# A change to a kernel

A Trainium2 kernel in Tile. Each change is traced through the code before it is run; then its result is given, and at the end why.

## The inputs

From the reference program:

~~~python
kernel_name = 'mk_adj_ffn_d2_adj_256_b86f90'
~~~

The reference program's inputs, by name, type and shape:

~~~text
x: float32 [128, 64, 256]
adj: float32 [128, 64, 64]
L0_gnn_gamma: float32 [256]
L0_gnn_beta: float32 [256]
L0_gnn_W_self: float32 [256, 256]
L0_gnn_W_neigh: float32 [256, 256]
L0_ffn_W1: float32 [256, 1024]
L0_ffn_b1: float32 [1024]
L0_ffn_Wg: float32 [1024, 8]
L0_ffn_bg: float32 [8]
L0_ffn_Wd: float32 [8, 1024, 256]
L0_ffn_bd: float32 [8, 256]
L1_gnn_W: float32 [256, 256]
L1_gnn_a: float32 [512, 1]
L1_gnn_gamma: float32 [256]
L1_gnn_beta: float32 [256]
L1_ffn_W_gat: float32 [256, 16]
L1_ffn_att_src: float32 [4, 4]
L1_ffn_att_dst: float32 [4, 4]
L1_ffn_b_gat: float32 [16]
L1_ffn_ln_gamma: float32 [16]
L1_ffn_ln_beta: float32 [16]
L1_ffn_W1: float32 [4, 256, 512]
L1_ffn_b1: float32 [4, 512]
L1_ffn_W2: float32 [4, 512, 256]
L1_ffn_b2: float32 [4, 256]
L1_ffn_edge_index: int32 [2, 1048576]
~~~

## The kernel

This version passes the check below. Parts that the changes do not touch are left out, as marked.

~~~python
import struct
from contextlib import ExitStack
from itertools import islice
import concourse.bass as bass
import concourse.tile as tile
from concourse import mybir
from concourse.masks import make_identity
from concourse._compat import with_exitstack
F32 = mybir.dt.float32
I32 = mybir.dt.int32
U32 = mybir.dt.uint32
U8 = mybir.dt.uint8
U16 = mybir.dt.uint16
# ... lines 14 to 17 left out
PSUM = bass.MemoryType.PSUM
DRAM = bass.MemoryType.DRAM
P = 128
NT = 64
N = P * NT
D = 256
GR = 4
PART = 2
FIRST, SECOND, COMBINE, TABLES = 2 * PART, 2 * PART + 1, 3 * PART + 1, 4 * PART + 2
RING = COMBINE - SECOND + 1
NG = NT // GR
# ... lines 29 to 35 stand in the diff
NEG = -9000000000000000.0
HALVES = (slice(0, 64), slice(64, 128))
HEADS = 4
NEXP = 4
HC = HEADS * NEXP
CH = HEADS + HC
# ... lines 42 to 46 left out
INNER = KEY + N
# ... lines 48 to 51 left out
KEPT = CHUNK // WIN * ROUNDS * 8 + MORE * 8
FIRSTS = 16
INNERS = 184
NB = 16
HB = NT // NB
ET = 9
LIST = NB * ET
PL = 24
NPC = 3
# ... lines 61 to 70 left out
def kernel_body(
    ctx: ExitStack,
# ... lines 73 to 101 left out
):
    nc = tc.nc
    V, S = nc.vector, nc.scalar
    FD = f0_w1.shape[1]
    NH = FD // P
    E0 = f0_wg.shape[1]
# ... lines 108 to 115 left out
    def spread(pool, ap, n, name, queue=nc.gpsimd):
# ... lines 117 to 119 left out
    const = ctx.enter_context(tc.tile_pool(name="const", bufs=1, reuse_waits="tile"))
# ... lines 121 to 123 left out
    ident = const.tile([P, P], F32, name="ident")
    make_identity(nc, ident)
# ... lines 126 to 134 left out
    def moments(raw, sm, df, var):
        V.tensor_tensor(sm, raw[:, :, :, 1], raw[:, :, :, 4], ALU.add)
        V.tensor_tensor(df, raw[:, :, :, 1], raw[:, :, :, 4], ALU.subtract)
# ... lines 138 to 148 left out
    n_slots = n_chunks * KEPT
    n_firsts = n_chunks * (CHUNK // WIN) * FIRSTS
    n_extra = -(-(INNERS + NB * PL) // PER)
    n_chunk = CHUNK // PER + 1
# ... lines 153 to 159 stand in the diff
    sums = const.tile([P, 2 * NT], F32, name="cnt")
    cnt, row_y = sums[:, 0:NT], sums[:, NT:].bitcast(I32)
    elt = dram.tile([NB, ET * P], BF16, name="elt")
    rest = const.tile([P, n_chunks + 2], F32, name="rest")
# ... lines 164 to 177 left out
        def tile(self, shape, dtype, name):
            views = self.views[name]
            self.at[name] += 1
            view = views[self.at[name] % len(views)]
            if len(shape) == 4:
                return view.rearrange("p (j n e) -> p j n e", n=shape[2], e=2)
            return view
    sorted_keys = {}
    facs = {}
    def factors_of(raw, eps, work, fac):
# ... lines 188 to 197 left out
        return last.ins
    class Keys:
        def __init__(self, pool):
            self.slots = pool.tile([P, n_slots], F32, name="slots")
            self.iota = []
            for n, name in ((P, "iota_l"), (NT, "iota_h")):
# ... lines 204 to 207 left out
                self.iota.append(wi)
            self.before = pool.tile([P, P], BF16, name="before")
# ... lines 210 to 271 left out
        def count(self, cs, hk, ps):
            first, end = cs[0] * KEPT, (cs[-1] + 1) * KEPT
# ... lines 274 to 386 left out
            V.tensor_copy(sorted_keys["pieces"][:, :, :, 0], some)
            V.tensor_scalar(some, bits, 13, 255, ALU.logical_shift_right, ALU.bitwise_and)
            V.tensor_copy(sorted_keys["pieces"][:, :, :, 1], some)
# ... lines 390 to 395 left out
            V.tensor_copy(sorted_keys["pieces"][:, :, :, 2], some)
    late = ctx.enter_context(ExitStack())
    with tc.tile_pool(name="w0", bufs=1, reuse_waits="tile") as w0, tc.tile_pool(name="kp", bufs=1, reuse_waits="tile") as kp:
        w1 = w0.tile([P, 2, FD], F32, name="w1")
# ... lines 400 to 407 left out
        sel = w0.tile([P, E0], F32, name="sel")
# ... lines 409 to 413 left out
        for h, to in zip(HALVES, spread_pos):
# ... lines 415 to 419 left out
        order = w0.tile([P, E0], F32, name="order")
        for e in range(E0):
            V.memset(order[:, e : e + 1], float(E0 - e))
        pos = w0.tile([P, NT], I32, name="pos")
        with tc.tile_pool(name="bg1", bufs=1, reuse_waits="tile") as bg1, tc.tile_pool(
            name="psg0", bufs=1, space=PSUM, reuse_waits="tile"
        ) as psg0:
            keys = Keys(kp)
            def hidden(zT, hTs):
                for q in range(NH):
                    hT = bh.tile([P, GR * P], F32, name="hT")
# ... lines 431 to 439 left out
            with tc.tile_pool(name="b2", bufs=1, reuse_waits="tile") as b2, tc.tile_pool(
                name="bh", bufs=NH + 2, reuse_waits="tile"
            ) as bh, tc.tile_pool(name="bg2", bufs=2, reuse_waits="tile") as bg2, tc.tile_pool(
                name="psb", bufs=2, space=PSUM
            ) as psb, tc.tile_pool(name="psa", bufs=3, space=PSUM) as psa, tc.tile_pool(
                name="kc", bufs=1, reuse_waits="tile"
            ) as keys.work:
# ... lines 447 to 494 left out
                M = PART * GR
                fac = bg1.tile([P, n_parts + 2, 4, M], F32, name="fac")
                shift = bg1.tile([P, n_parts + 2, 2, M], F32, name="shift")
                found = {}
                def next_found(i):
                    found[i] = bg2.tile([P, 2, M, 6], F32, name="raw"), bg2.tile([P, 2, M], F32, name="deg")
# ... lines 501 to 536 left out
                def graph(g):
# ... lines 538 to 559 left out
                        tx = psb.tile([P, GR * P], F32, name="tz")
# ... lines 561 to 566 left out
                    tb = psb.tile([P, GR * P], F32, name="tz")
# ... lines 568 to 572 left out
                    for n in range(GR + 1):
                        if n < GR:
# ... lines 575 to 584 left out
                            S.activation(us, pre[:, D : 2 * D], AF.Copy, scale=f[:, 3, m + n : m + n + 1])
                            pres[n] = pre, us
                            yield
                        if n:
                            k = n - 1
                            pre, us = pres.pop(k)
# ... lines 591 to 598 left out
                            S.activation(sp[:, k, :], pre[:, 0:D], AF.Abs)
# ... lines 600 to 602 left out
                    S.activation(sp, sp, AF.Exp, scale=-1.0)
                    S.activation(sp, sp, AF.Ln, bias=ones_col)
                    yield
                    V.tensor_tensor(x[:, tsl, :], x[:, tsl, :], sp, ALU.add)
                    raw = found[i + 1][0]
# ... lines 608 to 610 left out
                before = keys.before
# ... lines 612 to 614 left out
                for e in range(E0):
                    V.memset(base[:, e : e + 1], float(e * N))
# ... lines 617 to 628 left out
                V.tensor_copy(e_of_row, of_row)
                own_e = bg1.tile([P, E0], F32, name="own_e")
                V.tensor_scalar(own_e, iota_s[:, 0:E0], e_of_row, None, ALU.is_equal)
                none = bg1.tile([P, P], F32, name="none")
# ... lines 633 to 640 stand in the diff
                def gated(g):
                    i, m = g // PART + 2, g % PART * GR
                    zT = b2.tile([P, 2, GR * P], F32, name="zT")
                    zs = []
                    with tc.issue_after(gelus[-3]) if gelus else ExitStack():
                        for k in range(GR):
                            z = b2.tile([P, D], F32, name=f"z{k}")
                            S.activation(
# ... lines 649 to 654 left out
                            zs.append(z)
                    yield
                    for c in range(2):
                        tz = psb.tile([P, GR * P], F32, name="tz")
                        for k in range(GR):
                            nc.tensor.transpose(tz[:, k * P : k * P + P], zs[k][:, c * P : c * P + P], ident)
# ... lines 661 to 669 stand in the diff
                        j = q % 4
                        nc.tensor.matmul(
                            p4[32 * j : 32 * j + 32, :], wg[:, q, :], hTs[q], start=(q < 4), stop=(q >= NH - 4)
# ... lines 673 to 678 stand in the diff
                        nc.tensor.matmul(pl[:, k, :], l4[:, k * P : k * P + P], sel, start=True, stop=True)
                    yield
                    pr = bg2.tile([P, GR, E0], F32, name="pr")
                    m = bg2.tile([P, GR], F32, name="m")
                    V.tensor_reduce(m, pl, AX.X, ALU.max)
                    V.tensor_tensor(pr, pl, m.unsqueeze(2).to_broadcast([P, GR, E0]), ALU.subtract)
                    S.activation(pr, pr, AF.Exp)
# ... lines 686 to 702 left out
                    nc.tensor.matmul(pk, before, top.rearrange("p k e -> p (k e)"), start=True, stop=False)
# ... lines 704 to 711 left out
                    )
                    V.tensor_tensor(rk, rk, top, ALU.mult)
                    V.tensor_reduce(m, rk, AX.X, ALU.add)
                    V.tensor_copy(pos[:, GR * g : GR * g + GR], m)
# ... lines 716 to 729 stand in the diff
                    for v in of:
                        yield from v
                gone = fac[:, 0:6].rearrange("p i f m -> p (i f m)")
                n_early = gone[:, 0 : 2 * E0].rearrange("p (i e) -> p i e", e=E0)
                early_e = gone[0:1, 2 * E0 : 2 * E0 + EARLY].bitcast(I32)
                early_row = gone[0:1, 2 * E0 + EARLY : 2 * E0 + 2 * EARLY].bitcast(I32)
                why = "there are E0 experts, and no tile of theirs is past the last"
                def early_table():
                    used = 2 * E0 + 2 * EARLY
# ... lines 739 to 743 left out
                    past = take(EARLY * E0).rearrange("p (s e) -> p s e", e=E0)
                    es, cs = take(EARLY), take(EARLY)
                    pe = psg0.tile([P, GR * P], F32, name="ms")[:, 0:E0]
                    nc.tensor.matmul(pe, ones, run[:, NG - PART, 0, :], start=True, stop=True)
# ... lines 748 to 754 left out
                    V.tensor_scalar(so_far, so_far, float(EARLY), None, ALU.min)
                    V.memset(n_early[:, 1, 0:1], 0.0)
                    V.tensor_copy(n_early[:, 1, 1:], so_far[:, 0 : E0 - 1])
                    V.tensor_tensor(n_early[:, 0, :], so_far, n_early[:, 1, :], ALU.subtract)
                    yield
                    nth = iota_s[:, 0:EARLY]
                    V.tensor_tensor(
                        past,
                        nth.unsqueeze(2).to_broadcast([P, EARLY, E0]),
                        so_far.unsqueeze(1).to_broadcast([P, EARLY, E0]),
# ... lines 765 to 769 left out
                    V.tensor_tensor(past, past, n_early[:, 0:1, :].to_broadcast([P, EARLY, E0]), ALU.mult)
                    V.tensor_reduce(cs, past, AX.X, ALU.add)
                    V.tensor_tensor(cs, nth, cs, ALU.subtract)
                    V.scalar_tensor_tensor(cs, es, float(N // P), cs, ALU.mult, ALU.add)
                    V.tensor_scalar(early_row, cs[0:1, :], float(P), None, ALU.mult)
                    yield
                def early_slots():
                    _, rows_at = nc.values_load_multi_w_load_instructions(
                        early_row,
                        engines=(mybir.EngineType.SP,),
                        min_val=0,
                        max_val=E0 * N - P,
                        skip_runtime_bounds_check_because=why,
                    )
                    _, ex = nc.values_load_multi_w_load_instructions(
                        early_e,
                        engines=(mybir.EngineType.SP, mybir.EngineType.PE),
                        min_val=0,
# ... lines 788 to 821 stand in the diff
                            )
                        y = y_last if t == EARLY - 1 else b2.tile([P, D], F32, name=f"z{t % 2}")
                        V.tensor_tensor(y, py, bd, ALU.add)
                        queue = nc.sync if t < EARLY - 2 else nc.gpsimd
                        queue.dma_start(yrows[(NSLOT + t) * P : (NSLOT + t + 1) * P, :], y)
                        yield
                next_found(-1)
                for _ in look(0, -1):
# ... lines 830 to 832 left out
                for _ in look(1, 0):
                    pass
                chunks = iter(range(n_chunks))
                zeros = iter(range(0, (NSLOT + EARLY) * P, 8 * P))
                for i in range(n_parts + 2):
# ... lines 838 to 845 left out
                    if i < n_parts + 1:
                        streams.append((factors(), 6))
                    gs = range(PART * i, PART * i + PART)
                    if i < n_parts:
                        streams.append((chain(*map(graph, gs)), 15 * PART))
                    if i >= 2:
                        streams.append((chain(*(gated(g - 2 * PART) for g in gs)), 17 * PART))
                    if i == 1:
# ... lines 854 to 863 stand in the diff
                            for at in islice(zeros, 2):
                                nc.sync.dma_start(
                                    yrows[at : at + 8 * P, :].rearrange("(p r) (k f) -> p (r k) f", r=8, f=P),
                                    none.unsqueeze(1).to_broadcast([P, 8 * D // P, P]),
                                )
                    cs = [next(chunks) for _ in range((0, 1, 2, 2, 2, 3, 3, 3, 0, 0)[i])]
                    if cs:
                        streams.append((chain(*map(keys.collect, cs)), 8 * len(cs)))
# ... lines 872 to 883 left out
                    if i >= n_parts:
                        n = COUNTED * (KEPT // HE) * 3 // 8
                        streams.append((islice(counts, n), n))
                    if i == n_parts + 1:
                        streams.append((early_table(), 8))
# ... lines 889 to 892 left out
                def slot_tables():
                    flat1 = w1.rearrange("p c f -> p (c f)")
                    used = 0
                    def part(shape, dtype, name):
# ... lines 897 to 902 left out
                        t = flat1[0 : shape[0], used - -(-words // 8) * 8 :][:, 0:words]
# ... lines 904 to 924 left out
                    by_e = part([P, 3, E0], F32, "by_e")
# ... lines 926 to 944 left out
                    end = part([P, E0], F32, "end")
# ... lines 946 to 981 left out
                    V.scalar_tensor_tensor(slot_row[0:1, :], of[0], float(N), table[:, 0, :], ALU.mult, ALU.add)
                    unused = part([1, NSLOT], F32, "unused")
                    V.tensor_scalar(unused, iota_s[0:1, :], float(EARLY), None, ALU.add)
                    V.scalar_tensor_tensor(
                        unused, unused, end[0:1, E0 - 1 : E0], unused, ALU.is_ge, ALU.mult
# ... lines 987 to 989 left out
                    V.tensor_scalar(more_slots, end[:, E0 - 1 : E0], float(SURE), None, ALU.is_gt)
# ... lines 991 to 995 left out
                    V.tensor_tensor(up, at, final[:, 0, :], ALU.subtract)
                    posf = part([P, NT], F32, "posf")
                    V.tensor_copy(posf, pos)
                    move = part([P, NT], F32, "move")
                    to_early, to_late, top = (part([P, E0], F32, f"j{i}") for i in range(3))
                    V.tensor_tensor(to_late, final[:, 1, :], n_early[:, 1, :], ALU.subtract)
# ... lines 1002 to 1004 left out
                    V.tensor_tensor(to_early[:, 1:], n_early[:, 1, 1:], final[:, 1, 0 : E0 - 1], ALU.subtract)
                    V.tensor_scalar(to_early, to_early, float(P), float(NSLOT * P - N), ALU.mult, ALU.add)
                    V.tensor_tensor(to_early[:, 1:], to_early[:, 1:], up[:, 0 : E0 - 1], ALU.subtract)
                    V.tensor_scalar(row_y, posf, float(NSLOT * P), None, ALU.add)
                    for e in range(E0):
                        for edge, by in ((base, to_early), (top, to_late), (at, up)):
                            if e or by is not to_early:
                                V.tensor_scalar(
                                    move, posf, edge[:, e : e + 1], by[:, e : e + 1], ALU.is_ge, ALU.mult
# ... lines 1014 to 1020 stand in the diff
                    next(counts, None)
                    next(counts, None)
                for of in (tables, counts):
                    for _ in of:
                        pass
        keep = ctx.enter_context(tc.tile_pool(name="keep", bufs=1, side="right", reuse_waits="tile"))
        sorted_keys["pieces"] = keep.tile([P, NB, PL, NPC], BF16, name="pieces")
        for name in ("row", "tile"):
            sorted_keys[name] = keep.tile([P, NB, PL], BF16, name=f"key_{name}")
# ... lines 1030 to 1039 stand in the diff
                keys.psum, psl = pool("psp", 1, space=PSUM), pool("psl", 1, space=PSUM)
                steps = keys.finish(bm)
                counts = keys.count(range(COUNTED, n_chunks), HK, psl.tile([P, NT], F32, name="cnt_ps"))
                stores, gathers = [], []
                def apart(made, others):
                    for other in others:
                        tc.declare_no_dep(made.ins, other, reason="no two touch the same row")
                def back_first():
                    held = []
                    def add():
                        t, y = held.pop()
                        i, part = t % (PART * GR), t // (PART * GR)
# ... lines 1052 to 1054 left out
                        if i == PART * GR - 1 and part in facs:
                            facs["last"] = factors_of(raw, None, [m[:, None, :] for m in mfs], facs[part])
                    for t in range(BACKED * GR):
                        while done < t + E0 - 1:
                            yield
                        y = be.tile([P, D], F32, name="yearly")
                        got = nc.gpsimd.indirect_dma_start(
# ... lines 1062 to 1068 stand in the diff
                        held.append((t, y))
                        yield
# ... lines 1071 to 1077 stand in the diff
                            _, at = nc.values_load_multi_w_load_instructions(
                                slot_row[0:1, ssl],
                                engines=(mybir.EngineType.SP,),
                                min_val=0,
                                max_val=E0 * N - P,
                                skip_runtime_bounds_check_because=why,
# ... lines 1084 to 1131 stand in the diff
                wgat = c0.tile([P, 2, 32], F32, name="wgat")
                V.memset(wgat, 0.0)
                def weights():
                    nc.sync.dma_start(wx[:, :, 1 : D + 1], g1_w.rearrange("(c p) f -> p c f", p=P))
                    nc.sync.dma_start(wgat[:, :, HEADS:CH], f1_wgat.rearrange("(c p) f -> p c f", p=P))
                    v = c0.tile([P, 2], F32, name="v")
                    for i in range(2):
                        a = bs.tile([P, D], F32, name="bd")
                        nc.sync.dma_start(a, g1_a.rearrange("(i f) o -> i (f o)", i=2)[i : i + 1].to_broadcast([P, D]))
                        yield
                        for c in range(2):
                            pd = bs.tile([P, D], F32, name="y")
# ... lines 1144 to 1146 left out
                    for a, at in ((f1_asrc, 0), (f1_adst, CH)):
                        att = bs.tile([P, D], F32, name="bd")[:, 0:HC]
                        nc.sync.dma_start(att, row(a.rearrange("h c -> (h c)")).to_broadcast([P, HC]))
                        yield
                        pd = bs.tile([P, D], F32, name="y")[:, 0 : 2 * HC].rearrange("p (w c) -> p w c", w=2)
# ... lines 1152 to 1156 left out
                raws1 = [c0.tile([P, 1, PART * GR, 6], F32, name=f"raw_{i}") for i in range(BACKED // PART)]
                for i in range(FIRST // PART):
                    facs[i] = c0.tile([P, 3, 1, PART * GR], F32, name=f"fac_{i}")
                mfs = [c0.tile([P, PART * GR], F32, name=f"mf_{i}") for i in range(5)]
                more, back_early, last = weights(), back_first(), None
                for t, unit in enumerate(slots(0, SURE - EARLY)):
                    done = t
                    with tc.issue_after(last) if last is not None else ExitStack():
# ... lines 1165 to 1167 left out
                    if t >= SURE - EARLY - 8:
                        next(more, None)
                    last = unit
                for of in (steps, counts, more, back_early):
                    for _ in of:
                        pass
                of_keys.close()
                with tc.If(n_more > 0, preferred_fallthrough_block=False):
                    for _ in slots(SURE - EARLY, NSLOT - EARLY):
                        pass
    wp = ctx.enter_context(tc.tile_pool(name="w1p", bufs=1, reuse_waits="tile"))
    w1 = wp.tile([P, NEXP, 2, F1], F32, name="w1")
    w2 = wp.tile([P, NEXP, NH1, D], F32, name="w2")
    b1 = wp.tile([P, NEXP, NH1], F32, name="b1")
    b2 = wp.tile([P, NEXP * D], F32, name="b2")
# ... lines 1183 to 1190 left out
        for t, of in ((b2, f1_b2.rearrange("e f -> (e f)")), (bgat, f1_bgat), (lng, f1_lng), (lnb, f1_lnb)):
            nc.sync.dma_start(t, row(of).to_broadcast(t.shape))
    n_steps = NG + TABLES
    d1 = ctx.enter_context(tc.tile_pool(name="d1", bufs=1, reuse_waits="tile"))
    zp1 = ctx.enter_context(tc.tile_pool(name="zp1", bufs=1, reuse_waits="tile"))
# ... lines 1196 to 1219 left out
    to = {}
# ... lines 1221 to 1225 left out
    def experts(g, take):
        zT = zTs.pop(g)
        for e in range(NEXP):
            hTs = []
            for q in range(NH1):
# ... lines 1231 to 1235 left out
                hT = to["hT"]()
# ... lines 1237 to 1239 left out
            for k in range(GR):
                py = to["py"]()
# ... lines 1242 to 1254 left out
        engine, unit = pace
# ... lines 1256 to 1272 left out
    with ExitStack() as of_c:
        def pool(name, bufs, **more):
            return of_c.enter_context(tc.tile_pool(name=name, bufs=bufs, reuse_waits="tile", **more))
# ... lines 1276 to 1288 left out
        ring = c1.tile([P, RING, GR, D + 1], F32, name="ring")
# ... lines 1290 to 1313 left out
        def transposed(g, norm):
# ... lines 1315 to 1321 left out
            for c in range(2):
                tz = psc.tile([P, GR * P], F32, name="tz")
# ... lines 1324 to 1327 left out
        def first(g):
# ... lines 1329 to 1388 left out
        def combine(g):
            hp = ring[:, g % RING]
            hn = cz.tile([P, GR, D], F32, name="z")
            for k in range(GR):
                scale, _, mean = factors(g, 1, k)
# ... lines 1394 to 1405 left out
        def tables(g):
# ... lines 1407 to 1410 left out
            hT = psc.tile([P, D + 1], F32, name="ph")[:, 0:P]
# ... lines 1412 to 1426 left out
            rows = hps[:, 0 : 32 * GR].rearrange("p (k c) -> p k c", c=32)
# ... lines 1428 to 1436 left out
        to.update(
            {
                "two": False,
                "zT": lambda: zp1.tile([P, 2, GR * P], F32, name="zT"),
                "hT": lambda: hc.tile([P, GR * P], F32, name="hT"),
                "ph": lambda: psc.tile([P, GR * P], F32, name="p2"),
                "py": lambda: psc.tile([P, D + 1], F32, name="pw")[:, 0:D],
# ... lines 1444 to 1479 left out
    e1 = ctx.enter_context(tc.tile_pool(name="e1", bufs=1, reuse_waits="tile"))
# ... lines 1481 to 1584 left out
    def sort(b, pool, psum):
        at = pool.tile([P, PL, ET], BF16, name="at")
# ... lines 1587 to 1612 left out
        found = pool.tile([P, NPC, ET], F32, name="found")
# ... lines 1614 to 1634 left out
    def edges_of_lists(pool, psum, td3):
        behind = 3
        fss, fds, made, rows = {}, {}, {}, {}
        for step in range(ET * (NB + 2)):
            n, at = divmod(step, ET)
            if n < NB:
# ... lines 1641 to 1647 left out
                got = ahead.tile([P, CH], F32, name="got")
# ... lines 1649 to 1653 left out
                    to = pool.tile([P, ET, P], BF16, name="to")
# ... lines 1655 to 1700 left out
    ahead = ctx.enter_context(tc.tile_pool(name="ahead", bufs=5, reuse_waits="tile"))
    zp2 = ctx.enter_context(tc.tile_pool(name="zp2", bufs=1, reuse_waits="tile"))
    hp = ctx.enter_context(tc.tile_pool(name="hp", bufs=8, reuse_waits="tile"))
    yp = ctx.enter_context(tc.tile_pool(name="yp", bufs=6, reuse_waits="tile"))
    zps = iter((zp2, zp1) * NG)
    def places(psum, psy):
        return {
            "two": True,
            "zT": lambda: next(zps).tile([P, 2, GR * P], F32, name="zT"),
            "tz": lambda: psum.tile([P, GR * P], F32, name="ph"),
            "hT": lambda: hp.tile([P, GR * P], F32, name="hT"),
            "ph": lambda: psum.tile([P, GR * P], F32, name="ph"),
            "py": lambda: psy.tile([P, D], F32, name="py"),
            "y": lambda: yp.tile([P, D], F32, name="y"),
        }
    with tc.tile_pool(name="pp", bufs=1, reuse_waits="tile") as pp, tc.tile_pool(name="pse", bufs=4, space=PSUM, reuse_waits="tile") as pse, tc.tile_pool(
        name="psy", bufs=2, space=PSUM
    ) as psy, tc.tile_pool(name="psm", bufs=1, space=PSUM, reuse_waits="tile") as psm:
# ... lines 1719 to 1730 left out
        none = e1.tile([P, D], F32, name="none")
        nc.gpsimd.memset(none, 0.0)
        for of in (prologue(to["tz"], pp), sort(lists[0], pp, psm), sort(lists[1], pp, psm)):
            for _ in of:
                next(units)
    with tc.tile_pool(name="ei", bufs=2, reuse_waits="tile") as eip, tc.tile_pool(name="em", bufs=1, reuse_waits="tile") as emp, tc.tile_pool(
# ... lines 1737 to 1790 left out
    gp = ctx.enter_context(tc.tile_pool(name="gp", bufs=1, reuse_waits="tile"))
    psf = ctx.enter_context(tc.tile_pool(name="psf", bufs=4, space=PSUM))
    psy = ctx.enter_context(tc.tile_pool(name="psy", bufs=2, space=PSUM))
# ... lines 1794 to 1799 left out
    sends = []
# ... lines 1801 to 1857 left out
        to = gate[:, :, t0:t1]
# ... lines 1859 to 1868 left out
    def route(h, pool, ranks, psum):
# ... lines 1870 to 1890 left out
        end = pool.tile([P, NEXP + 1], F32, name="end")
# ... lines 1892 to 1896 left out
        first = pool.tile([P, NEXP], F32, name="first")
# ... lines 1898 to 1903 left out
            at = pool.tile([P, RT], F32, name="at")
# ... lines 1905 to 1923 left out
    def send(h, pool):
        sends, zs = [], {}
        def load(t):
            zs[t] = pool.tile([P, D], F32, name="zn")
            g, k = divmod(h * RT + t, GR)
            nc.sync.dma_start(zs[t], zns[g, :, k * D : k * D + D])
        load(0)
        for t in range(RT):
# ... lines 1932 to 1934 left out
            for j in range(2):
                z = to["y"]()
                paced_copy(z, zn)
                sent = nc.gpsimd.indirect_dma_start(
# ... lines 1939 to 1944 left out
    sz = ctx.enter_context(tc.tile_pool(name="sz", bufs=2, reuse_waits="tile"))
    sending = send(0, sz)
    with tc.tile_pool(name="ga", bufs=1, reuse_waits="tile") as ga, tc.tile_pool(
        name="em", bufs=2, reuse_waits="tile"
    ) as emp, tc.tile_pool(name="psm", bufs=1, space=PSUM, reuse_waits="tile") as psm:
        before = ga.tile([P, P], BF16, name="before")
# ... lines 1951 to 1983 left out
        for taken, _ in enumerate(edges_of_lists(emp, psm, td3)):
# ... lines 1985 to 1997 left out
        for _ in steps:
# ... lines 1999 to 2020 left out
    with tc.tile_pool(name="gd", bufs=1, reuse_waits="tile") as gd:
        steps = gates(gd, 0, T0, {})
        for _ in sending:
# ... lines 2024 to 2026 left out
        for _ in steps:
# ... lines 2028 to 2031 left out
    f2 = ctx.enter_context(tc.tile_pool(name="f2", bufs=2, reuse_waits="tile"))
    fb = ctx.enter_context(tc.tile_pool(name="fb", bufs=2, reuse_waits="tile"))
    fa = ctx.enter_context(tc.tile_pool(name="fa", bufs=7, reuse_waits="tile"))
    def pairs():
        experts_of = {}
        def load(h, i):
            if i % GR == 0:
                n = min(GR, PAIRS - i)
                _, ex = nc.values_load_multi_w_load_instructions(
                    pair_e[h][0:1, i : i + n],
                    engines=(mybir.EngineType.SP, mybir.EngineType.PE),
                    min_val=0,
                    max_val=NEXP - 1,
                    skip_runtime_bounds_check_because="there are NEXP experts",
                )
                experts_of.update({i + k: bass.ds(ex[k], 1) for k in range(n)})
            e = experts_of.pop(i)
            z = fp.tile([P, 2, D], F32, name="zin")
            nc.sync.dma_start(z, zslots[h][2 * P * i : 2 * P * i + 2 * P].rearrange("(k p) f -> p k f", p=P))
            w1e = fp.tile([P, 2, F1], F32, name="w1e")
            behind[:] = [nc.sync.dma_start(w1e, f1_w1[e].rearrange("e (c p) f -> p (e c) f", p=P)).ins]
            b1e = fp.tile([P, NH1], F32, name="b1e")
            nc.sync.dma_start(b1e, b1[:, e, :].rearrange("p e q -> p (e q)"))
            b2e = fp.tile([P, D], F32, name="b2e")
            nc.sync.dma_start(b2e, f1_b2[e, :].to_broadcast([P, D]))
            return e, z, w1e, b1e, b2e
        def turned(z):
            tz = to["ph"]()
            for c in range(2):
                for k in range(2):
                    at = (2 * c + k) * P
                    nc.tensor.transpose(tz[:, at : at + P], z[:, k, c * P : c * P + P], ident)
            zT = fp.tile([P, 2, 2 * P], F32, name="zTp")
            S.copy(zT.rearrange("p c n -> p (c n)"), tz)
            return zT
        of = [(h, i) for h in range(PARTS) for i in range(PAIRS)]
        loaded = [load(*of[0]), load(*of[1])]
        ahead = turned(loaded[0][1])
        for m, (h, i) in enumerate(of):
            e, _, w1e, b1e, b2e = loaded.pop(0)
# ... lines 2072 to 2074 left out
            hTs = []
            for q in range(NH1):
# ... lines 2077 to 2081 left out
                hT = to["hT"]()[:, 0 : 2 * P]
# ... lines 2083 to 2088 left out
            for k in range(2):
                py = to["py"]()
# ... lines 2091 to 2103 left out
    def back(h):
        later = 5
        got, ys = {}, {}
        for n in range(2 * RT + later):
            if n < 2 * RT:
                t, j = divmod(n, 2)
                got[n] = fa.tile([P, D], F32, name="back")
# ... lines 2111 to 2124 left out
    stored = kept()
    with tc.tile_pool(name="fp", bufs=3, reuse_waits="tile") as fp:
# ... lines 2127 to 2132 left out
    for _ in moves[1]:
        pass
    steps = back(PARTS - 1)
    for n, _ in enumerate(units):
# ... lines 2137 to 2139 left out
    for of in (stored, steps):
        for _ in of:
# ... lines 2142 to 2171 left out
_OUTS = [((128, 64, 256), "float32")]
def kernel(**inputs):
# ... lines 2174 to 2180 left out
    for name in _INS:
        a = _np.ascontiguousarray(inputs[name])
        arrays[f"in_{name}_dram"] = a
        args.append(nc.dram_tensor(f"in_{name}_dram", a.shape, _mybir.dt.from_np(a.dtype), kind="ExternalInput").ap())
    for i, (shape, dtype) in enumerate(_OUTS):
        dt = _mybir.dt.from_np(_np.dtype(dtype))
        args.append(nc.dram_tensor(f"out_{i}_dram", shape, dt, kind="ExternalOutput").ap())
# ... lines 2188 to 2190 left out
    got = tuple(r.results[0][f"out_{i}_dram"] for i in range(len(_OUTS)))
    return got[0]
~~~

## The check

Each version is built for the chip and then run in the instruction-level simulator with its race detector on. The run must end, and the outputs must be finite and agree with the reference within bounds. A version can fail by a data race, a semaphore race, a deadlock, NaN or inf, wrong values, a read of memory that it has not written, or a refusal by the build. The simulator fills memory that was never written with NaN and refuses most reads of bytes that still belong to an earlier tile. Tile gives a tile its slot at its first write; tiles of one tag take their slots in the order in which the code first writes them, while other ready work may be reordered; a deadlock over slots is found when the kernel is built. The race detector takes semaphore waits and drains, with what follows from them, as order. Queue order serves between TensorE's matmuls and transposes, except in the row-tile case below; on another engine it does not order a compute instruction's write after an earlier compute instruction's read, whatever the distance. It also counts as data races, when nothing orders them, two engines on one PSUM bank and 32-partition quadrant, reads included; two matmuls from different row tiles of one tiling mode into one bank and quadrant; and two Pool instructions in which different Q7 cores both read or both write the same 16 partitions, the cores being counted from each operand's start partition. A wait on an engine's compute instruction covers its earlier compute instructions. Most reads of SBUF or PSUM bytes last written under another tensor's name are refused, padding included.

## Change 1, to the kernel above

~~~diff
--- before.py
+++ after.py
@@ -29,7 +29,6 @@
 NSLOT = 72
 SURE = 68
 EARLY = 8
-AHEAD = 3
 BACKED = 3 * PART
 COUNTED, HE = 4, 8
 EPS = 1e-5
@@ -153,7 +152,8 @@
     n_left = n_chunks * n_chunk + n_firsts // PER + n_extra
     dram = ctx.enter_context(tc.tile_pool(name="dram", bufs=1, space=DRAM))
     left = dram.tile([n_left, P, PER], F32, name="left")
-    hrows = dram.tile([E0 * N * 2, FD], U16, name="hrows")
+    hrows = dram.tile([E0 * N, FD // 2], F32, name="hrows")
+    halves = dram.tile([E0 * N * 2, FD // 2], U16, name="halves")
     yrows = dram.tile([(NSLOT + EARLY) * P, D], F32, name="yrows")
     psel = const.tile([P, NT], F32, name="psel")
     off = const.tile([P, NT, 64], U8, name="off")
@@ -633,8 +633,8 @@
                 nc.gpsimd.memset(none, 0.0)
                 run = bg1.tile([P, NG + 1, GR, E0], BF16, name="run")
                 V.memset(run[:, 0, 0, :], 0.0)
-                sends = []
-                def alone(send):
+                sends, half_sends = [], []
+                def alone(send, sends):
                     for other in sends:
                         tc.declare_no_dep(send.ins, other, reason="no two write the same row")
                     sends.append(send.ins)
@@ -661,9 +661,20 @@
                         S.copy(zT[:, c, :], tz)
                         yield
                     hTs = []
-                    rows = b2.tile([P, 2 * GR, FD], U16, name="rows")
+                    rows = b2.tile([P, GR, FD // 2], F32, name="rows")
+                    half_rows = b2.tile([P, 2 * GR, FD // 2], U16, name="half_rows")
+                    def turned(q):
+                        th = psb.tile([P, GR * P], F32, name="tz")
+                        for k in range(GR):
+                            nc.tensor.transpose(th[:, k * P : k * P + P], hTs[q][:, k * P : k * P + P], ident)
+                        at = q // 2 * P
+                        S.copy(rows[:, :, at : at + P], th.rearrange("p (k n) -> p k n", k=GR))
                     for q, _ in enumerate(hidden(zT, hTs)):
-                        nc.sync.dma_start_transpose(rows[:, :, q * P : q * P + P], hTs[q].bitcast(U16))
+                        if q % 2:
+                            at = q // 2 * P
+                            nc.sync.dma_start_transpose(half_rows[:, :, at : at + P], hTs[q].bitcast(U16))
+                            if q > 1:
+                                turned(q - 3)
                         yield
                     p4 = psg0.tile([P, GR * P], F32, name="ms")
                     for q in range(NH):
@@ -673,6 +684,7 @@
                         )
                     l4 = bh.tile([P, GR * P], F32, name="hT")
                     S.activation(l4, p4, AF.Identity, bias=bg)
+                    turned(NH - 2)
                     yield
                     pl = psg0.tile([P, GR * P], F32, name="ms")[:, 0 : GR * E0].rearrange("p (k e) -> p k e", e=E0)
                     for k in range(GR):
@@ -716,14 +728,23 @@
                     p2 = psg0.tile([P, GR * P], F32, name="ms")[:, 0 : 2 * GR].rearrange("p (k h) -> p k h", h=2)
                     for j in range(2):
                         nc.tensor.matmul(p2[:, :, j], spread_pos[j], m, start=True, stop=True)
+                    for k in range(GR):
+                        t = GR * g + k
+                        alone(
+                            nc.gpsimd.indirect_dma_start(
+                                hrows, bass.IndirectOffsetOnAxis(ap=pos[:, t : t + 1], axis=0), rows[:, k, :], None
+                            ),
+                            sends,
+                        )
+                    yield
                     at = pr.rearrange("p k e -> p (k e)")[:, 0 : 2 * GR].bitcast(I32)
                     V.tensor_scalar(at, p2.rearrange("p k h -> p (k h)"), 2.0, odd, ALU.mult, ALU.add)
-                    yield
                     for j in range(2 * GR):
                         alone(
                             nc.gpsimd.indirect_dma_start(
-                                hrows, bass.IndirectOffsetOnAxis(ap=at[:, j : j + 1], axis=0), rows[:, j, :], None
-                            )
+                                halves, bass.IndirectOffsetOnAxis(ap=at[:, j : j + 1], axis=0), half_rows[:, j, :], None
+                            ),
+                            half_sends,
                         )
                     yield
                 def chain(*of):
@@ -788,34 +809,47 @@
                         max_val=E0 - 1,
                         skip_runtime_bounds_check_because=why,
                     )
-                    loaded = {}
+                    loaded, turned_ = {}, {}
                     def load(t):
-                        loaded[t] = []
-                        for i in range(0, FD, GR * P):
-                            h = bh.tile([P, GR * P], F32, name="hT")
-                            got = nc.sync.dma_start_transpose(
-                                h.bitcast(U16).rearrange("p (q r) -> p q r", q=GR),
-                                hrows[bass.ds(rows_at[t] * 2, 2 * P), i : i + GR * P],
-                            )
-                            for other in sends[-PART * GR * 2 :]:
-                                tc.declare_no_dep(got.ins, other, reason="rows of an early tile were sent before")
-                            loaded[t].append(h)
+                        h = bh.tile([P, GR * P], F32, name="hT")
+                        got = nc.sync.dma_start(h, hrows[bass.ds(rows_at[t], P), :])
+                        for other in sends[-PART * GR :]:
+                            tc.declare_no_dep(got.ins, other, reason="rows of an early tile were sent before")
+                        hB = bh.tile([P, GR * P], F32, name="hT")
+                        got = nc.sync.dma_start_transpose(
+                            hB.bitcast(U16).rearrange("p (q r) -> p q r", q=GR),
+                            halves[bass.ds(rows_at[t] * 2, 2 * P), :],
+                        )
+                        for other in half_sends[-PART * GR * 2 :]:
+                            tc.declare_no_dep(got.ins, other, reason="rows of an early tile were sent before")
+                        loaded[t] = h, hB
+                    def turn(t):
+                        h, hB = loaded.pop(t)
+                        th = psb.tile([P, GR * P], F32, name="tz")
+                        for k in range(GR):
+                            nc.tensor.transpose(th[:, k * P : k * P + P], h[:, k * P : k * P + P], ident)
+                        hA = bh.tile([P, GR * P], F32, name="hT")
+                        S.copy(hA, th)
+                        turned_[t] = hA, hB
                     load(0)
                     load(1)
+                    turn(0)
                     yield
                     for t in range(EARLY):
                         if t + 2 < EARLY:
                             load(t + 2)
                         if t + 2 == EARLY:
                             y_last = bh.tile([P, GR * P], F32, name="hT")[:, 0:D]
-                        hT = loaded.pop(t)
+                        if t + 1 < EARLY:
+                            turn(t + 1)
+                        hT = turned_.pop(t)
                         bd = b2.tile([P, D], F32, name=f"z{2 + t % 2}")
                         nc.sync.dma_start(bd, f0_bd[bass.ds(ex[t], 1), :].to_broadcast([P, D]))
                         py = psb.tile([P, GR * P], F32, name="ph")[:, 0:D]
                         for q in range(NH):
                             nc.tensor.matmul(
                                 py,
-                                hT[q // GR][:, q % GR * P : q % GR * P + P],
+                                hT[q % 2][:, q // 2 * P : q // 2 * P + P],
                                 wd[:, bass.ds(ex[t], 1), q, :].rearrange("p e f -> p (e f)"),
                                 start=(q == 0),
                                 stop=(q == NH - 1),
@@ -854,10 +888,14 @@
                         with tc.issue_after(first_made[-1]):
                             for e in range(E0):
                                 nc.sync.dma_start(
-                                    hrows[2 * e * N : 2 * (e * N + P), :].rearrange(
+                                    hrows[e * N : e * N + P, :].rearrange("p (k f) -> p k f", f=P),
+                                    none.unsqueeze(1).to_broadcast([P, FD // 2 // P, P]),
+                                )
+                                nc.sync.dma_start(
+                                    halves[2 * e * N : 2 * (e * N + P), :].rearrange(
                                         "(p r) (k f) -> p (r k) f", r=2, f=2 * P
                                     ),
-                                    none.bitcast(U16).unsqueeze(1).to_broadcast([P, FD // P, 2 * P]),
+                                    none.bitcast(U16).unsqueeze(1).to_broadcast([P, FD // 2 // P, 2 * P]),
                                 )
                     if i >= 2:
                         with tc.issue_after(gelus[-1]) if gelus else ExitStack():
@@ -1014,7 +1052,29 @@
                                 )
                                 V.tensor_tensor(row_y, row_y, move, ALU.add)
                         yield
-                tables = slot_tables()
+                def bias_tables():
+                    flat1 = w1.rearrange("p c f -> p (c f)")[0:96, :]
+                    at = 896
+                    by_e = flat1[:, at : at + 512].bitcast(BF16).rearrange("p (e n) -> p e n", e=E0)
+                    pieces = flat1[:, at + 512 : at + 640].bitcast(BF16)
+                    b = flat1[:, at + 640 : at + 896]
+                    r = flat1[:, at + 896 : at + 1152]
+                    V.memset(b, 0.0)
+                    V.tensor_copy(by_e, sel[0:96, :].unsqueeze(2).to_broadcast([96, E0, P]))
+                    for i in range(3):
+                        nc.sync.dma_start(b[32 * i : 32 * i + E0, :], f0_bd)
+                    yield
+                    V.tensor_copy(pieces, b)
+                    for i in (1, 2):
+                        V.tensor_tensor(r, b, pieces, ALU.subtract)
+                        for j in range(i, 3):
+                            rows = slice(32 * j, 32 * j + 32)
+                            V.tensor_copy(b[rows, :], r[rows, :])
+                            V.tensor_copy(pieces[rows, :], b[rows, :])
+                        yield
+                    biases["by_e"], biases["pieces"] = by_e, pieces
+                biases = {}
+                tables = chain(bias_tables(), slot_tables())
                 early = early_slots()
                 for _ in early:
                     next(tables, None)
@@ -1030,10 +1090,10 @@
         c0 = late.enter_context(tc.tile_pool(name="c0", bufs=1, side="right", reuse_waits="tile"))
         if True:
             with tc.tile_pool(name="bs", bufs=3, reuse_waits="tile") as bs, tc.tile_pool(
-                name="bt", bufs=AHEAD + 1, reuse_waits="tile"
-            ) as bt, tc.tile_pool(name="be", bufs=3, reuse_waits="tile") as be, tc.tile_pool(
-                name="psy", bufs=4, space=PSUM, reuse_waits="tile"
-            ) as psy, ExitStack() as of_keys:
+                name="bt", bufs=2, reuse_waits="tile"
+            ) as bt, tc.tile_pool(name="be", bufs=2, reuse_waits="tile") as be, tc.tile_pool(name="bz", bufs=3, reuse_waits="tile") as bz, tc.tile_pool(
+                name="psy", bufs=3, space=PSUM, reuse_waits="tile"
+            ) as psy, tc.tile_pool(name="pst", bufs=3, space=PSUM, reuse_waits="tile") as pst, ExitStack() as of_keys:
                 def pool(name, bufs, **more):
                     return of_keys.enter_context(tc.tile_pool(name=name, bufs=bufs, reuse_waits="tile", **more))
                 bm, keys.work, keys.twice = pool("bm", 1), pool("kw", 1), pool("kt", 2)
@@ -1062,7 +1122,6 @@
                             y, None, yrows, bass.IndirectOffsetOnAxis(ap=row_y[:, t : t + 1], axis=0)
                         )
                         gathers.append(got.ins)
-                        apart(got, stores[t + E0 :])
                         yield
                         if held:
                             add()
@@ -1071,7 +1130,7 @@
                     yield
                     add()
                 def slots(first, end):
-                    found, loaded = {}, {}
+                    found, loaded, turned = {}, {}, {}
                     def load(t):
                         if t % GR == 0:
                             ssl = slice(t, t + GR)
@@ -1084,48 +1143,67 @@
                             )
                             _, ex = nc.values_load_multi_w_load_instructions(
                                 slot_e[0:1, ssl],
-                                engines=(mybir.EngineType.SP, mybir.EngineType.PE),
+                                engines=(mybir.EngineType.PE,),
                                 min_val=0,
                                 max_val=E0 - 1,
                                 skip_runtime_bounds_check_because=why,
                             )
                             _, to = nc.values_load_multi_w_load_instructions(
                                 slot_y[0:1, ssl],
-                                engines=(mybir.EngineType.SP,),
+                                engines=(mybir.EngineType.Activation,),
                                 min_val=0,
                                 max_val=(NSLOT - 1) * P,
                                 skip_runtime_bounds_check_because=why,
                             )
                             for k in range(GR):
                                 found[t + k] = at[k], ex[k], to[k]
-                        hT = loaded[t] = bt.tile([P, NH, P], F32, name="hTt")
+                        h = bz.tile([P, FD // 2], F32, name="hin")
+                        nc.sync.dma_start(h, hrows[bass.ds(found[t][0], P), :])
+                        hB = bz.tile([P, NH // 2, P], F32, name="hB")
                         nc.sync.dma_start_transpose(
-                            hT.rearrange("p q r -> p (q r)").bitcast(U16).rearrange("p (q r) -> p q r", q=NH),
-                            hrows[bass.ds(found[t][0] * 2, 2 * P), :],
+                            hB.rearrange("p q r -> p (q r)").bitcast(U16).rearrange("p (q r) -> p q r", q=NH // 2),
+                            halves[bass.ds(found[t][0] * 2, 2 * P), :],
                         )
-                    for t in range(first, min(first + AHEAD, end)):
+                        loaded[t] = h, hB
+                    def turn(t):
+                        h, hB = loaded.pop(t)
+                        hA = bt.tile([P, NH // 2, P], F32, name="hA")
+                        th = pst.tile([P, GR * P], F32, name="th")
+                        for k in range(GR):
+                            nc.tensor.transpose(th[:, k * P : k * P + P], h[:, k * P : k * P + P], ident)
+                        S.copy(hA.rearrange("p q n -> p (q n)"), th)
+                        turned[t] = hA, hB
+                    for t in range(first, min(first + 2, end)):
                         load(t)
+                    turn(first)
                     for t in range(first, end):
-                        if t + AHEAD < end:
-                            load(t + AHEAD)
-                        (_, e, to), hT = found.pop(t), loaded.pop(t)
-                        bd = bs.tile([P, D], F32, name="bd")
-                        nc.sync.dma_start(bd, f0_bd[bass.ds(e, 1), :].to_broadcast([P, D]))
+                        if t + 2 < end:
+                            load(t + 2)
+                        if t + 1 < end:
+                            turn(t + 1)
+                        (_, e, to), hT = found.pop(t), turned.pop(t)
                         py = psy.tile([P, D], F32, name="py")
+                        nc.tensor.matmul(
+                            py,
+                            biases["by_e"][:, bass.ds(e, 1), :].rearrange("p e n -> p (e n)"),
+                            biases["pieces"],
+                            start=True,
+                            stop=False,
+                        )
                         for q in range(NH):
                             nc.tensor.matmul(
                                 py,
-                                hT[:, q, :],
+                                hT[q % 2][:, q // 2, :],
                                 wd[:, bass.ds(e, 1), q, :].rearrange("p e f -> p (e f)"),
-                                start=(q == 0),
+                                start=False,
                                 stop=(q == NH - 1),
                             )
                         y = bs.tile([P, D], F32, name="y")
-                        add_bd = V.tensor_tensor(y, py, bd, ALU.add).ins
-                        stored = nc.sync.dma_start(yrows[bass.ds(to, P), :], y)
+                        made_y = S.copy(y, py).ins
+                        stored = nc.scalar.dma_start(yrows[bass.ds(to, P), :], y)
                         apart(stored, stores + gathers)
                         stores.append(stored.ins)
-                        yield add_bd
+                        yield made_y
                 n_more = nc.values_load(more_slots[0:1, 0:1], min_val=0, max_val=1)
                 wx = c0.tile([P, 2, D + 1], F32, name="wx")
                 w2r = c0.tile([P, 2, 64], F32, name="w2r")
~~~

### Trace

1. The hunks, in order.
 - `AHEAD` goes.
 - DRAM `hrows` becomes `[E0*N, 512]` F32, and `halves` `[2*E0*N, 512]` U16 is new.
 - `alone` takes its list, and `half_sends` is new.
 - `gated`: `rows` becomes `[P,4,512]` F32, `half_rows` `[P,8,512]` U16 is new, and PE transposes go through psb `tz`.
 - `turned(NH - 2)` follows `l4`.
 - F32 scatters use `pos`; U16 scatters go to `halves`; a yield moves.
 - `early_slots`: two loads per tile plus `turn`, using `hT` and `tz`.
 - Zero fills for both DRAM tensors.
 - `bias_tables` takes columns 896..2047 of `w1`, partitions 0..95.
 - Pools: bt 4 to 2, be 3 to 2, bz 3 (new), psy 4 to 3, pst 3 (new).
 - `back_first` loses one `apart`.
 - `slots`: new loads, a bias matmul, an ACT evacuation and an ACT store.

2. Sizes. `by_e` takes 512 words, which are 1024 bf16 = E0*P, so E0 = 8. `l4` and the early `hT[q // GR]` indexing fit NH = 8, so FD = 1024 and FD//2 = 512 = GR*P. The `w1` tile has 2*1024 = 2048 words, and 896 + 1152 = 2048 ends inside it.

3. Do both writers in `gated` cover their tiles? At q = 1, 3, 5, 7 the DMA transpose writes half columns 0, 128, 256, 384. `turned(q - 3)` runs at q = 3, 5, 7 for chunks 0, 2, 4, and `turned(6)` runs later, giving `rows` columns 0, 128, 256, 384. Each covers four blocks, so all 512 columns are written before the scatters. `hTs[6]` is still live: eight hidden tiles plus `l4` make 9 of the 10 `hT` slots. The next group's writes follow these reads through tile releases.

4. Do the scatter indices match? `rows[:, k, :]` has partition = token, and `pos[:, 4g+k]` is that token's row, copied from `m` earlier. The U16 transpose gives block j, partition p = U16 column 128j+p: token (128j+p)//2, half p%2. `at` is 2*pos + odd, spread by `spread_pos`, the same map as before with rows half as wide. Maximum index 2*E0*N - 1 fits `halves`.

5. The moved yield leaves `p2` in psg0's single `ms` slot while other streams may ask for it. Could slots deadlock? The reader of `p2` is `V.tensor_scalar`, needing only `p2`, `odd` and `pr`. It needs nothing from the stream that waits for the slot, so it can run and release. `pl` is likewise held over a yield.

6. Fills: `hrows[e*N : e*N+128]` as `[128,4,128]`, and `halves` over 256 rows as p=128, r=2, k=2, f=256, giving `[128,4,256]` against the broadcast `[P,4,256]`. Shapes match. They precede the first `gated` at i = 2, and no exemption removes fill-to-send order.

7. Early tiles. `sends[-8:]` and `half_sends[-16:]` both cover the last PART groups. The early counts come from `run[:, NG - PART]`, so those sends are of later rows. `hB` from 256x512 U16 gives `[128,4,256]`: word t of block c is chunk 2c+1 of token t. The matmul takes `hT[q % 2]`, block q//2: even from `hA`, odd from `hB`. Correct. Slots at t = 0: h1, hB1, hA0, hB0, h2, hB2, then hA1, at most 8 with h0 still draining. At t = 6 no load happens, and `y_last` is written at t = 7. Ten slots suffice. Two `tz` buffers are each read by one copy.

8. Two transposing DMA streams corrupt each other, as the Trainium skill's page "DMA: Bandwidth & Descriptors" states. All `dma_start_transpose` calls printed are on `nc.sync`. The new ACT stores are plain copies, so no second transposing stream appears.

9. Bias arithmetic. The three DMAs place `f0_bd` at partitions 0..7, 32..39, 64..71; the memset zeroes the rest. Pieces start as bf16(b). i=1: r = b - pieces, quadrants 1 and 2 take r. i=2: quadrant 2 takes the second residue. The sum is a three-piece split. `sel` sums the four 32-row groups of `p4`, so it selects p%32 = e, and `by_e` broadcasts it over 128 output rows. K = 96 from partition 0 is a full-height tile like K = 128. The group starts on the bias (`start=True`); the eight later matmuls use `start=False` in one bank. Legal operands.

10. Do `slot_tables` parts run past column 896 on partitions 0..95? They are allocated upward from `used = 0` and run after `bias_tables`. Printed ones: by_e 24, end 8, unused 72, posf 64, move 64, three of 8, roughly 260 words. The `table` and comparison parts are left out, so the total cannot be formed; no printed line shows an overlap.

11. Space. `rows` was 16384 bytes; now 8192 + 8192. bt was 4*4096 = 16384; now bt 2*2048 plus bz 3*(2048+2048) = 16384. be drops 1024. PSUM: psy 3 + pst 3 + psl 1 + psp 1 tag = 8 banks exactly, if psp has one tag. psp's tags are left out; psg0 is closed by then.

12. Slot loop. Before t=0: loads 0, 1, turn 0. At t: load t+2, turn t+1, matmul t. `hB` live: t, t+1, t+2 = 3 of 3; `hA` 2 of 2. A middle trip t=20 reuses `hB` of t=19, whose matmuls are already written. At t=59 no load or turn. The second call, 60..63, begins with 60%4 = 0, so `found` is filled. Registers: `at` on SP, `ex` on PE, `to` on Activation, each matching its sole user. The `bd` DMA that needed `ex` on SP is gone here.

13. be at 2: gather t is issued while t-1 is held, then `add` frees t-1. Two are enough. Removing `apart(got, ...)` adds waits on earlier stores; those stores do not depend on this gather. Later stores stay exempt from gathers, touching other rows, and `done >= t + E0 - 1` remains.

14. `issue_after(last)` now names an ACT copy, so only ACT work of the side streams is queued behind it. That copy needs `py` and a `y` slot, both from earlier code; no cycle. `y` to ACT DMA is a tracked dependency, so the store waits for the copy's completion.

15. Forecast: layout, slots and orders close as traced. The riskiest new access is the long-lived `biases["by_e"]` and `pieces` in `w1`. `at = 896` keeps them above every part printed, though the full part list is not visible; the eight-bank PSUM fit is the second risk. A pass is the likelier result.

Verdict before the run: it passes the check (chance of passing: 75 in 100).

### Result

The version passed the check. It also gave the right result on a Trainium2 chip.

## Why change 1 passed

A near version failed with a data race:

~~~text
RaceCondition: Single-core race (core 0)
READ(yrows_71) without proper synchronization with prior op WRITE(yrows_71) that updates DMAHW5_49 to 480, but this READ only waited on DMAHW5_49 >= 464. Both are SDMA packets (numbered per (queue, engine) ring, over the whole run, in the order their producers registered them): prior is packets on HWDGE queue of Activation (qActDynamicHW) engines 0,1,2,3,4,5,6,7,8,9,10,11,12,13,14,15 (#13 on engine 0); current is packet #200 on SWDGE queue 0 (qPoolDynamic) engine 8: different DMA queues, and nothing but a waited semaphore orders packets across queues. Remedy: wait the earlier DMA's semaphore b [cut]
[cut]
~~~

From that version to this one:

~~~diff
--- before.py
+++ after.py
@@ -1123,5 +1123,4 @@
                         )
                         gathers.append(got.ins)
-                        apart(got, stores[t + E0 :])
                         yield
                         if held:
~~~

The delicate place is `yrows`: stores now leave on Activation's queue (`stored = nc.scalar.dma_start(yrows[bass.ds(to, P), :], y)`), while gathers read through Pool's indirect DMA. The near version differs by one line, `apart(got, stores[t + E0 :])`, which removed the gather's dependency on every store already listed from index `t + E0` on.

Its message names a read on `qPoolDynamic` and a prior write on `qActDynamicHW`. The read waited for 464, the write brings the semaphore to 480: exactly one increment of 16 short. The read is likely a gather and the write likely a store.

Without the line, Tile keeps the dependency of `got` on every earlier store, so the wait covers them. The rule, from the message and the Trainium skill's DMA page alike, is that different queues give no completion order; the waited semaphore does. The remaining `apart(stored, stores + gathers)` exempts only a later store from earlier stores and gathers. The added waits close no cycle, because an earlier store does not need this gather.

The exemption also stands in the starting kernel, where stores went out on `nc.sync` after a vector add. What ordered the pair there is not printed; likely waits reached through that other queue and engine. Which real rows the pair shares rests on left-out slot tables.

The trace in hindsight. The forecast was right. Step 13 decided it: removing the exemption adds waits on earlier stores, and those stores do not need the gather. It did not say that keeping the line would race once the stores sit on Activation's queue, and step 15 ranked other places as riskiest.

Steps 10 and 11 rested on left-out table parts and psp tags, and step 9 on the left-out filling of `sel`. The result settles the `w1` overlap as far as the checked outputs show, and the PSUM fit. The near version's fault, the exempted gather, is absent here; no chip run of that version is shown.

To carry over. When stores move to another issuing engine's queue, recheck every `declare_no_dep` between them and reads of the same DRAM tensor, since the order that covered an exempted pair may go with the old queue; dropping an exemption only needs a check that the restored wait closes no cycle.
